# A change to a kernel

A Trainium2 kernel in Tile. Each change is traced through the code before it is run; then its result is given, and at the end why.

## The inputs

From the reference program:

~~~python
kernel_name = 'mk_adaln_ffn_d2_seqx_r4_dd6d52'
~~~

The reference program's inputs, by name, type and shape:

~~~text
x: float32 [128, 64, 1024]
cond_128: float32 [128, 128]
fside_S_0: float32 [64]
L0_cond_W0: float32 [128, 128]
L0_cond_b0: float32 [128]
L0_cond_W1: float32 [128, 128]
L0_cond_b1: float32 [128]
L0_cond_W2: float32 [128, 8]
L0_cond_b2: float32 [8]
L0_cond_weight: float32 [8, 64, 64, 1]
L0_cond_bias_k: float32 [8, 64]
L0_ffn_A: float32 [1024, 128]
L0_ffn_B: float32 [1024, 128]
L0_ffn_bias: float32 [1024]
L1_cond_weight: float32 [64, 16, 9]
L1_cond_c_weight: float32 [64, 128]
L1_ffn_W_up: float32 [1024, 1024]
L1_ffn_gate_w: float32 [4, 1024]
L1_ffn_expert_bias: float32 [4]
L1_ffn_lora_A: float32 [4, 8, 1024]
L1_ffn_lora_B: float32 [4, 1024, 8]
~~~

## The kernel

This version passes the check below.

~~~python
from contextlib import ExitStack
import numpy as np
import concourse.bass as bass
import concourse.tile as tile
from concourse import mybir
from concourse.masks import make_identity
from concourse._compat import with_exitstack
F32 = mybir.dt.float32
AF = mybir.ActivationFunctionType
ALU = mybir.AluOpType
AX = mybir.AxisListType
PSUM = bass.MemoryType.PSUM
P = 128
NB, CH, L = 128, 64, 1024
NPAIR = NB // 2
GP = 2
NG = NPAIR // GP
NC = L // P
Q = 8
GC = 16
NGC = CH // GC
BG = 2 * NGC
PAD = 4
E, R = 4, 8
ER = E * R
GL = E + ER
COLS = ((0, 340), (340, 342), (682, 342))
NX = 3
NBD = 3
FIRST = 4
PK = tuple(np.cumsum([0, P, P, 1, 1, P, 8, 8, CH, CH, E]).tolist())
@with_exitstack
def block(ctx: ExitStack, tc: tile.TileContext, a: dict, out: bass.AP):
    nc = tc.nc
    const = ctx.enter_context(tc.tile_pool(name="const", bufs=1))
    xpool = ctx.enter_context(tc.tile_pool(name="xpool", bufs=7))
    xtp = ctx.enter_context(tc.tile_pool(name="xtp", bufs=4))
    ps = ctx.enter_context(tc.tile_pool(name="ps", bufs=4, space=PSUM))
    psb = ctx.enter_context(tc.tile_pool(name="psb", bufs=1, space=PSUM))
    ps1 = ctx.enter_context(tc.tile_pool(name="ps1", bufs=1, space=PSUM))
    xbp = ctx.enter_context(tc.tile_pool(name="xbp", bufs=2))
    x1d = ctx.enter_context(tc.tile_pool(name="x1d", bufs=NX, space=bass.MemoryType.DRAM))
    bcp = ctx.enter_context(tc.tile_pool(name="bcp", bufs=3))
    z0p = ctx.enter_context(tc.tile_pool(name="z0p", bufs=2))
    cvp = ctx.enter_context(tc.tile_pool(name="cvp", bufs=1))
    ytp = ctx.enter_context(tc.tile_pool(name="ytp", bufs=2))
    sp = ctx.enter_context(tc.tile_pool(name="sp", bufs=2))
    dram = ctx.enter_context(tc.tile_pool(name="dram", bufs=1, space=bass.MemoryType.DRAM))
    ET = mybir.EngineType
    ctx.enter_context(tc.manual_schedule(engines={ET.PE, ET.Pool, ET.SP, ET.Activation, ET.DVE}))
    def bank(name):
        return ps.tile([P, 512], F32, tag="bank", name=name)
    def loaded(name, shape, src=None, pool=const, eng=nc.sync):
        t = pool.tile(shape, F32, tag=name, name=name)
        eng.dma_start(t, a[name] if src is None else src)
        return t
    ident = const.tile([P, P], F32, name="ident")
    make_identity(nc, ident)
    xs, xts, bds, bcs = {}, {}, {}, {}
    def load_x(pr, eng=nc.gpsimd):
        xts[pr] = xtp.tile([P, NC, P], F32, tag="xt", name=f"xt{pr}")
        xs[pr] = xpool.tile([P, L], F32, tag="x", name=f"x{pr}")
        eng.dma_start(xts[pr], a["xt"][pr])
        eng.dma_start(xs[pr], a["x"][pr])
    BD = []
    for i in range(NBD):
        t = const.tile([P, GP, 2, CH], F32, name=f"bd{i}")
        nc.vector.memset(t, 0.0)
        BD.append(t)
    pk = const.tile([P, PK[-1]], F32, name="pk")
    nc.sync.dma_start(pk[:, : PK[4]], a["pk"][:, : PK[4]])
    nc.sync.dma_start(pk[:, PK[4] :], a["pk"][:, PK[4] :])
    condT, w0, b0, b1, w1, w2, b2, cwT, fs, ebias = (pk[:, f:t] for f, t in zip(PK, PK[1:]))
    warm = const.tile([P, 1], F32, name="warm")
    nc.vector.memset(warm, 0.0)
    nc.scalar.activation(warm, warm, AF.Gelu)
    bk = loaded("bias_k", [8, CH])
    bt = loaded("B", [P, NC, P])
    load_x(0, nc.sync)
    at = loaded("AT", [P, L])
    wk = loaded("wk", [P, 8, 2, CH], eng=nc.scalar)
    fbias = loaded("ffn_bias", [P, L], a["ffn_bias"].unsqueeze(0).partition_broadcast(P), eng=nc.scalar)
    wups = []
    def load_wup(k, eng):
        first, n = COLS[k]
        cols = slice(first + GL if k else 0, first + GL + n)
        wups.append(const.tile([P, NC, cols.stop - cols.start], F32, name=f"wup{k}"))
        eng.dma_start(wups[k], a["wup"][:, :, cols])
    X = []
    for i in range(NX):
        t = cvp.tile([P, BG, P + 1], F32, tag=f"X{i}", name=f"X{i}")
        nc.gpsimd.memset(t[0 : P // 2, :, 0:1], 0.0)
        nc.gpsimd.memset(t[P // 2 : P, :, P : P + 1], 0.0)
        X.append(t)
    att = const.tile([P, 4, 32], F32, name="att")
    nc.gpsimd.memset(att, 0.0)
    ones = const.tile([P, P], F32, name="ones")
    nc.gpsimd.memset(ones, 1.0)
    rank = const.tile([P, E], F32, name="rank")
    for e in range(E):
        nc.gpsimd.memset(rank[:, e : e + 1], float(E - e))
    sel = const.tile([P, FIRST, CH, 2], F32, name="sel")
    nc.vector.tensor_copy(
        sel,
        ident[:, : 2 * FIRST].rearrange("p (t b) -> p t b", b=2).unsqueeze(2).to_broadcast([P, FIRST, CH, 2]),
    )
    aggd = dram.tile([NB, CH, CH], F32, name="aggd")
    smalld = dram.tile([NB, 2, CH], F32, name="smalld")
    def load_cond(g):
        if g * GP >= FIRST:
            bds[g] = BD[g % NBD]
            for b in range(2):
                nc.sync.dma_start(
                    bds[g].rearrange("(r two) t b o -> two r t b o", two=2)[b, :, :, b, :],
                    aggd.rearrange("(t two) r o -> two r t o", two=2)[b, :, g * GP : (g + 1) * GP],
                )
        bcs[g] = bcp.tile([P, GP, 2, 2, CH], F32, tag="bc", name=f"bc{g}")
        nc.sync.dma_start(
            bcs[g].rearrange("p t b k o -> p (t b k o)"),
            smalld[2 * g * GP : 2 * (g + 1) * GP]
            .rearrange("b k o -> (b k o)")
            .unsqueeze(0)
            .partition_broadcast(P),
        )
    def mlp(w, h, b, name):
        p = bank(f"p{name}")
        nc.tensor.matmul(p[:, :NB], w, h, start=True, stop=True)
        o = const.tile([P, NB], F32, tag=name, name=name)
        nc.scalar.activation(o, p[:, :NB], AF.Gelu, bias=b)
        return o
    def condition():
        h = mlp(w1, mlp(w0, condT, b0, "h0"), b1, "h1")
        p = bank("plogit")
        nc.tensor.matmul(p[:, :8], h, w2, start=True, stop=True)
        lg = const.tile([P, 8], F32, name="lg0")
        nc.vector.tensor_tensor(lg, p[:, :8], b2, ALU.add)
        nmx = const.tile([P, 1], F32, name="nmx")
        nc.vector.tensor_reduce(nmx, lg, AX.X, ALU.max, negate=True)
        ex = const.tile([P, 8], F32, name="ex")
        nc.scalar.activation(ex, lg, AF.Exp, bias=nmx)
        sm = const.tile([P, 1], F32, name="sm")
        nc.vector.tensor_reduce(sm, ex, AX.X, ALU.add)
        rs = const.tile([P, 1], F32, name="rs")
        nc.vector.reciprocal(rs, sm)
        nc.vector.tensor_scalar(att[:, :, :8], ex.unsqueeze(1).to_broadcast([P, 4, 8]), rs, None, ALU.mult)
    def turn_att():
        p = bank("pattT")
        nc.tensor.transpose(p[:, :P], att.rearrange("p j k -> p (j k)"), ident)
        nc.scalar.copy(attT, p[:, :P])
    bred = const.tile([P, P], F32, name="bred")
    def b_sums():
        p = bank("pbsum")
        nc.tensor.matmul(p[:8, :P], ones[:, :8], bred, start=True, stop=True)
        nc.tensor.matmul(p[:, P : P + 1], bred, ones[:, :1], start=True, stop=True)
        nc.scalar.copy(bs8, p[:8, :P])
        nc.scalar.copy(bsum, p[:, P : P + 1])
    attx, bdx, mv = {}, {}, {}
    def own_att(pr):
        p = bank(f"pattx{pr}")
        nc.tensor.matmul(p[:, :8], sel[:, pr].rearrange("p o b -> p (o b)"), att[:, 0, :8], start=True, stop=True)
        attx[pr] = const.tile([P, 8], F32, name=f"attx{pr}")
        nc.vector.tensor_copy(attx[pr], p[:, :8])
    def own_bias(pr):
        mv[pr] = const.tile([8, 2, CH], F32, name=f"mv{pr}")
        for b in range(2):
            nc.scalar.activation(mv[pr][:, b], bk, AF.Copy, scale=attT[:8, 2 * pr + b : 2 * pr + b + 1])
    def own_bd(pr):
        bdx[pr] = const.tile([P, 2, CH], F32, name=f"bdx{pr}")
        for k in range(8):
            w = attx[pr][:, k : k + 1]
            if k == 0:
                nc.vector.tensor_scalar(bdx[pr], wk[:, k], w, None, ALU.mult)
            else:
                nc.vector.scalar_tensor_tensor(bdx[pr], wk[:, k], w, bdx[pr], ALU.mult, ALU.add)
    bs8 = const.tile([8, P], F32, name="bs8")
    attT = const.tile([P, NB], F32, name="attT")
    bsum = const.tile([P, 1], F32, name="bsum")
    def condition_rest():
        p = bank("psmall")
        nc.tensor.matmul(p[:, :CH], attT[:8, :], bk, start=True, stop=True)
        nc.tensor.matmul(p[:, CH : 2 * CH], condT, cwT, start=True, stop=True)
        small = const.tile([NB, 2, CH], F32, name="small")
        nc.scalar.copy(small[:, 0], p[:, :CH])
        nc.vector.tensor_tensor(small[:, 1], p[:, CH : 2 * CH], fs, ALU.add)
        return small
    def agg_all():
        agg = const.tile([NB, 4, 2, 512], F32, name="agg")
        for h in range(2):
            ps4 = [bank(f"pagg{h}_{j}") for j in range(4)]
            for j in range(4):
                rows = slice(32 * j, 32 * (j + 1))
                nc.tensor.matmul(ps4[j], attT[rows, :], wa[rows, h], start=True, stop=True)
            for j in range(4):
                if j % 2:
                    nc.scalar.copy(agg[:, j, h], ps4[j])
                else:
                    nc.vector.tensor_copy(agg[:, j, h], ps4[j])
        nc.sync.dma_start(aggd.rearrange("b i o -> b (i o)"), agg.rearrange("b j h n -> b (j h n)"))
    xbs, z0s, yts, opened = {}, {}, {}, {}
    def layer0_in(pr):
        xt = xts.pop(pr)
        pxb = bank(f"pxb{pr}")
        for c in range(NC):
            nc.tensor.matmul(pxb[:, :P], xt[:, c, :], bt[:, c, :], start=(c == 0), stop=(c == NC - 1))
        xb = xbp.tile([P, P], F32, tag="xb", name=f"xb{pr}")
        nc.scalar.copy(xb, pxb[:, :P])
        xbs[pr] = xb
    def layer0_mix(pr):
        g, t = pr // GP, pr % GP
        own = pr < FIRST
        pz = bank(f"pz{pr}")
        bd = bdx[pr] if own else bds[g][:, t]
        nc.tensor.matmul(pz[:, :P], xbs.pop(pr), bd.rearrange("p b o -> p (b o)"), start=True, stop=not own)
        z0 = z0p.tile([P, P], F32, tag="z0", name=f"z0_{pr}")
        to = z0.rearrange("k (o b) -> k b o", b=2)
        pzv = pz[:, :P].rearrange("k (b o) -> k b o", b=2)
        if own:
            nc.tensor.matmul(pz[:, :P], bs8, mv[pr].rearrange("k b o -> k (b o)"), start=False, stop=True)
            nc.scalar.copy(to, pzv)
        else:
            nc.vector.scalar_tensor_tensor(to, bcs[g][:, t, :, 0, :], bsum, pzv, ALU.mult, ALU.add)
        z0s[pr] = z0
    def layer0_out(pr, cond=None):
        x, z0 = xs[pr], z0s.pop(pr)
        xt = X[pr % NX]
        d = x1d.tile([Q, P, P], F32, tag="x1d", name=f"x1d{pr}")
        dv = d.rearrange("q (c g) m -> (q c) g m", g=BG)
        h = P // 2
        for hf in range(2):
            cols = slice(hf * 512, (hf + 1) * 512)
            qs = slice(hf * Q // 2, (hf + 1) * Q // 2)
            pd = bank(f"pd{pr}_{hf}")
            nc.tensor.matmul(pd, z0, at[:, cols], start=True, stop=True)
            nc.vector.tensor_tensor(x[:, cols], pd, x[:, cols], ALU.add)
            nc.sync.dma_start(
                d[qs].rearrange("q r m -> r q m"), x[:, cols].rearrange("r (q m) -> r q m", m=P)
            )
        if cond is not None:
            nc.sync.dma_start(smalld, cond)
        nc.sync.dma_start(xt[h:, :, :P], dv[:h])
        nc.sync.dma_start(xt[:h, :, 1 : P + 1], dv[h:])
    def conv(pr, batches=(0, 1)):
        xt = X[pr % NX]
        if 0 in batches:
            yts[pr] = ytp.tile([P, Q, P], F32, tag="yt", name=f"yt{pr}")
        yt = yts[pr]
        for b in batches:
            pc = bank(f"pc{pr}_{b}")
            for g in range(NGC):
                for s in range(2):
                    nc.tensor.matmul(
                        pc[:, g * P : (g + 1) * P],
                        xt[:, 2 * g + b, s : s + P],
                        ws[:, g, s, :],
                        start=(s == 0),
                        stop=(s == 1),
                    )
            nc.vector.tensor_tensor(
                yt.rearrange("m q (o g two) -> m two g q o", two=2, g=NGC)[:, b],
                pc.rearrange("m (g q o) -> m g q o", g=NGC, q=Q),
                bcs[pr // GP][:, pr % GP, b, 1, :]
                .rearrange("m (g o) -> m g o", g=NGC)
                .unsqueeze(2)
                .to_broadcast([P, NGC, Q, GC]),
                ALU.add,
            )
    def ffn_bank(pr, k):
        x, yt = xs[pr], yts[pr]
        first, n = COLS[k]
        of = GL if k == 0 else 0
        if k == 0:
            opened[pr] = [
                psb.tile([P, 512], F32, tag="base0", name=f"pb0_{pr}"),
                psb.tile([P, 2, 512], F32, tag="base", name=f"pb{pr}"),
            ]
        pb = opened[pr][0] if k == 0 else opened[pr][1][:, k - 1]
        for c in range(NC):
            nc.tensor.matmul(
                pb[:, : of + n], yt[:, c, :], wups[k][:, c], start=(c == 0), stop=(c == NC - 1 and k == 0)
            )
        if k:
            return
        lg = sp.tile([P, E], F32, tag="lg", name=f"lg{pr}")
        nc.vector.tensor_tensor(lg, pb[:, :E], ebias, ALU.add)
        mx = sp.tile([P, 1], F32, tag="mx", name=f"mx{pr}")
        nc.vector.tensor_reduce(mx, lg, AX.X, ALU.max)
        sc = sp.tile([P, E], F32, tag="sc", name=f"sc{pr}")
        nc.vector.scalar_tensor_tensor(sc, lg, mx, rank, ALU.is_equal, ALU.mult)
        ms = sp.tile([P, 1], F32, tag="ms", name=f"ms{pr}")
        nc.vector.tensor_reduce(ms, sc, AX.X, ALU.max)
        oh = sp.tile([P, E], F32, tag="oh", name=f"oh{pr}")
        nc.vector.tensor_scalar(oh, sc, ms, None, ALU.is_equal)
        zm = sp.tile([P, 3, E, R], F32, tag="zm", name=f"zm{pr}")
        for j in range(3):
            nc.vector.tensor_tensor(
                zm[:, j],
                pb[:, E:GL].rearrange("p (e r) -> p e r", e=E),
                oh.unsqueeze(2).to_broadcast([P, E, R]),
                ALU.mult,
            )
        nc.vector.tensor_tensor(x[:, :n], pb[:, GL : GL + n], x[:, :n], ALU.add)
        opened[pr].append(zm)
    def ffn_turn(pr):
        zm = opened[pr].pop()
        pzt = ps1.tile([3 * ER, P], F32, tag="zt", name=f"pzt{pr}")
        nc.tensor.transpose(pzt, zm.rearrange("p k e r -> p (k e r)"), ident)
        zt = sp.tile([3 * ER, P], F32, tag="zts", name=f"zt{pr}")
        nc.scalar.copy(zt, pzt)
        opened[pr].append(zt)
    def ffn_out(pr):
        x = xs.pop(pr)
        _, pb, zt = opened.pop(pr)
        del yts[pr]
        pl = bank(f"pl{pr}")
        for k, (first, n) in enumerate(COLS):
            rows = slice(k * ER, (k + 1) * ER)
            to = pb[:, k - 1, :n] if k else pl[:, :n]
            nc.tensor.matmul(to, zt[rows, :], lb[rows, :n], start=(k == 0), stop=True)
        n = COLS[0][1]
        nc.vector.tensor_tensor(x[:, :n], pl[:, :n], x[:, :n], ALU.add)
        xv = x[:, n:].rearrange("p (k c) -> p k c", k=2)
        nc.vector.tensor_tensor(xv, pb[:, :, : COLS[1][1]], xv, ALU.add)
        nc.sync.dma_start(out[pr], x)
    def add_fbias(pr, eng):
        eng.tensor_tensor(xs[pr], xs[pr], fbias, ALU.add)
    condition()
    nc.vector.tensor_reduce(bred, bt.rearrange("p c k -> p k c"), AX.X, ALU.add)
    ws = loaded("ws", [P, NGC, 2, P], eng=nc.scalar)
    own_att(0)
    turn_att()
    own_bias(0)
    layer0_in(0)
    b_sums()
    own_bd(0)
    add_fbias(0, nc.vector)
    layer0_mix(0)
    load_wup(0, nc.scalar)
    small = condition_rest()
    layer0_out(0, small)
    load_cond(0)
    load_wup(1, nc.sync)
    load_x(1, nc.sync)
    load_wup(2, nc.sync)
    lb = loaded("lb", [3 * ER, COLS[1][1]])
    for pr in range(1, FIRST):
        own_att(pr)
        own_bias(pr)
        own_bd(pr)
    add_fbias(1, nc.gpsimd)
    load_x(2)
    load_x(3)
    wa = loaded("wa", [P, 2, 512], eng=nc.gpsimd)
    conv(0)
    for pr in range(NPAIR):
        ahead, more = pr + 2, pr + 1 < NPAIR
        if pr + 4 < NPAIR:
            load_x(pr + 4)
        if pr % GP == 0 and pr + GP < NPAIR and pr:
            load_cond(pr // GP + 1)
        if ahead < NPAIR:
            add_fbias(ahead, nc.gpsimd)
        ffn_bank(pr, 0)
        if pr == 0:
            layer0_in(1)
            layer0_mix(1)
            layer0_out(1)
            load_cond(1)
        ffn_bank(pr, 1)
        ffn_turn(pr)
        ffn_bank(pr, 2)
        ffn_out(pr)
        if pr == 1:
            agg_all()
        if ahead < NPAIR:
            layer0_in(ahead)
        if more:
            conv(pr + 1, (0,))
        if ahead < NPAIR:
            layer0_mix(ahead)
        if more:
            conv(pr + 1, (1,))
        if ahead < NPAIR:
            layer0_out(ahead)
def _by_rows(v):
    v = v.reshape(2, NGC, GC, *v.shape[2:])
    return np.moveaxis(v, (2, 1, 0), (0, 1, 2)).reshape(P, *v.shape[3:])
def _by_channel(w, axis):
    return np.take(w, np.arange(CH).reshape(NGC, GC).T.ravel(), axis)
def _phased(w):
    return w.reshape(*w.shape[:-1], P, Q).swapaxes(-1, -2).reshape(w.shape)
def _rows(w):
    n = w.shape[0]
    return _phased(w).T.reshape(Q, P, n).transpose(1, 0, 2)
def _banks(w):
    n = COLS[1][1]
    return np.concatenate([np.pad(w[:, f : f + k], ((0, 0), (0, n - k))) for f, k in COLS])
def _taps(w):
    ws = np.zeros((Q, GC, NGC, 2, Q, GC), w.dtype)
    for g in range(NGC):
        own = w[g * GC : (g + 1) * GC]
        for s in range(2):
            for p in range(Q):
                for q in range(Q):
                    k = Q * s + p - q
                    if 0 <= k < w.shape[2]:
                        ws[p, :, g, s, q, :] = own[:, :, k].T
    return ws.reshape(P, NGC, 2, P)
def kernel(**inputs):
    import concourse.bacc as bacc
    from concourse.bass_utils import run_bass_kernel_spmd
    i = {k: np.asarray(v) for k, v in inputs.items()}
    x = _phased(np.stack([_by_rows(i["x"][2 * t : 2 * t + 2]) for t in range(NPAIR)]))
    w = _by_channel(_by_channel(i["L0_cond_weight"][..., 0], 1), 2).transpose(2, 0, 1)[..., None]
    lora_a = i["L1_ffn_lora_A"].reshape(ER, L)
    arrays = {
        "x": x,
        "xt": x.reshape(NPAIR, P, NC, P).transpose(0, 3, 2, 1),
        "pk": np.concatenate(
            [
                i["cond_128"].T,
                i["L0_cond_W0"],
                i["L0_cond_b0"][:, None],
                i["L0_cond_b1"][:, None],
                i["L0_cond_W1"],
                i["L0_cond_W2"],
                np.tile(i["L0_cond_b2"], (P, 1)),
                i["L1_cond_c_weight"].T,
                np.tile(i["fside_S_0"], (P, 1)),
                np.tile(i["L1_ffn_expert_bias"], (P, 1)),
            ],
            1,
        ),
        "wk": np.stack(
            [np.pad(w, ((0, 0),) * 3 + ((b, 1 - b),)) for b in range(2)], 1
        ).reshape(P, 8, CH, 2).swapaxes(2, 3),
        "wa": np.pad(
            w[..., 0].swapaxes(0, 1).reshape(8, 4, 1024).swapaxes(0, 1), ((0, 0), (0, 24), (0, 0))
        ).reshape(P, 2, 512),
        "bias_k": _by_channel(i["L0_cond_bias_k"], 1),
        "AT": _phased(i["L0_ffn_A"].T),
        "B": _rows(i["L0_ffn_B"].T),
        "ffn_bias": _phased(i["L0_ffn_bias"]),
        "ws": _taps(i["L1_cond_weight"]),
        "wup": np.concatenate(
            [_rows(np.concatenate([i["L1_ffn_gate_w"], lora_a])), _phased(_rows(i["L1_ffn_W_up"]))], -1
        ),
        "lb": _banks(_phased(i["L1_ffn_lora_B"].transpose(0, 2, 1).reshape(ER, L))),
    }
    arrays = {k: np.ascontiguousarray(v) for k, v in arrays.items()}
    nc = bacc.Bacc("TRN2", target_bir_lowering=False, num_devices=1)
    aps = {
        k: nc.dram_tensor(f"in_{k}", v.shape, mybir.dt.from_np(v.dtype), kind="ExternalInput").ap()
        for k, v in arrays.items()
    }
    out = nc.dram_tensor("out", (NPAIR, P, L), F32, kind="ExternalOutput").ap()
    with tile.TileContext(nc) as tc:
        block(tc, aps, out)
    r = run_bass_kernel_spmd(nc, [{f"in_{k}": v for k, v in arrays.items()}], core_ids=[0])
    got = r.results[0]["out"].reshape(NPAIR, GC, NGC, 2, Q, P)
    return np.ascontiguousarray(got.transpose(0, 3, 2, 1, 5, 4)).reshape(NB, CH, L)
~~~

## The check

Each version is built for the chip and then run in the instruction-level simulator with its race detector on. The run must end, and the outputs must be finite and agree with the reference within bounds. A version can fail by a data race, a semaphore race, a deadlock, NaN or inf, wrong values, a read of memory that it has not written, or a refusal by the build. The simulator fills memory that was never written with NaN and refuses most reads of bytes that still belong to an earlier tile. Tile gives a tile its slot at its first write; tiles of one tag take their slots in the order in which the code first writes them, while other ready work may be reordered; a deadlock over slots is found when the kernel is built. The race detector takes semaphore waits and drains, with what follows from them, as order. Queue order serves between TensorE's matmuls and transposes, except in the row-tile case below; on another engine it does not order a compute instruction's write after an earlier compute instruction's read, whatever the distance. It also counts as data races, when nothing orders them, two engines on one PSUM bank and 32-partition quadrant, reads included; two matmuls from different row tiles of one tiling mode into one bank and quadrant; and two Pool instructions in which different Q7 cores both read or both write the same 16 partitions, the cores being counted from each operand's start partition. A wait on an engine's compute instruction covers its earlier compute instructions. Most reads of SBUF or PSUM bytes last written under another tensor's name are refused, padding included.

## Change 1, to the kernel above

~~~diff
--- before.py
+++ after.py
@@ -24,20 +24,21 @@
 E, R = 4, 8
 ER = E * R
 GL = E + ER
-COLS = ((0, 340), (340, 342), (682, 342))
+HC = NC // 2
+N = 512
+GT = 64
 NX = 3
 NBD = 3
-FIRST = 4
+FIRST = 6
 PK = tuple(np.cumsum([0, P, P, 1, 1, P, 8, 8, CH, CH, E]).tolist())
 @with_exitstack
 def block(ctx: ExitStack, tc: tile.TileContext, a: dict, out: bass.AP):
     nc = tc.nc
     const = ctx.enter_context(tc.tile_pool(name="const", bufs=1))
-    xpool = ctx.enter_context(tc.tile_pool(name="xpool", bufs=7))
-    xtp = ctx.enter_context(tc.tile_pool(name="xtp", bufs=4))
+    xpool = ctx.enter_context(tc.tile_pool(name="xpool", bufs=8))
+    xtp = ctx.enter_context(tc.tile_pool(name="xtp", bufs=3))
     ps = ctx.enter_context(tc.tile_pool(name="ps", bufs=4, space=PSUM))
     psb = ctx.enter_context(tc.tile_pool(name="psb", bufs=1, space=PSUM))
-    ps1 = ctx.enter_context(tc.tile_pool(name="ps1", bufs=1, space=PSUM))
     xbp = ctx.enter_context(tc.tile_pool(name="xbp", bufs=2))
     x1d = ctx.enter_context(tc.tile_pool(name="x1d", bufs=NX, space=bass.MemoryType.DRAM))
     bcp = ctx.enter_context(tc.tile_pool(name="bcp", bufs=3))
@@ -45,13 +46,15 @@
     cvp = ctx.enter_context(tc.tile_pool(name="cvp", bufs=1))
     ytp = ctx.enter_context(tc.tile_pool(name="ytp", bufs=2))
     sp = ctx.enter_context(tc.tile_pool(name="sp", bufs=2))
+    sums = ctx.enter_context(tc.tile_pool(name="sums", bufs=1))
+    tmp = ctx.enter_context(tc.tile_pool(name="tmp", bufs=1))
     dram = ctx.enter_context(tc.tile_pool(name="dram", bufs=1, space=bass.MemoryType.DRAM))
     ET = mybir.EngineType
     ctx.enter_context(tc.manual_schedule(engines={ET.PE, ET.Pool, ET.SP, ET.Activation, ET.DVE}))
     def bank(name):
         return ps.tile([P, 512], F32, tag="bank", name=name)
-    def loaded(name, shape, src=None, pool=const, eng=nc.sync):
-        t = pool.tile(shape, F32, tag=name, name=name)
+    def loaded(name, shape, src=None, tag=None, eng=nc.sync):
+        t = const.tile(shape, F32, tag=tag or name, name=name)
         eng.dma_start(t, a[name] if src is None else src)
         return t
     ident = const.tile([P, P], F32, name="ident")
@@ -80,12 +83,20 @@
     at = loaded("AT", [P, L])
     wk = loaded("wk", [P, 8, 2, CH], eng=nc.scalar)
     fbias = loaded("ffn_bias", [P, L], a["ffn_bias"].unsqueeze(0).partition_broadcast(P), eng=nc.scalar)
-    wups = []
-    def load_wup(k, eng):
-        first, n = COLS[k]
-        cols = slice(first + GL if k else 0, first + GL + n)
-        wups.append(const.tile([P, NC, cols.stop - cols.start], F32, name=f"wup{k}"))
-        eng.dma_start(wups[k], a["wup"][:, :, cols])
+    W = {}
+    def load_w(name, eng):
+        pool = tmp if name == "12" else const
+        W[name] = pool.tile([P, HC, N], F32, tag="tmp" if name == "12" else f"w{name}", name=f"w{name}")
+        eng.dma_start(W[name], a[f"w{name}"])
+    def w_sums():
+        for name, x, y, op in (
+            ("T1", "12", "11", ALU.subtract),
+            ("T2", "22", "T1", ALU.subtract),
+            ("T3", "22", "12", ALU.subtract),
+            ("-T4", "21", "T2", ALU.subtract),
+        ):
+            W[name] = const.tile([P, HC, N], F32, name=f"w{name}")
+            nc.vector.tensor_tensor(W[name], W[x], W[y], op)
     X = []
     for i in range(NX):
         t = cvp.tile([P, BG, P + 1], F32, tag=f"X{i}", name=f"X{i}")
@@ -104,6 +115,8 @@
         sel,
         ident[:, : 2 * FIRST].rearrange("p (t b) -> p t b", b=2).unsqueeze(2).to_broadcast([P, FIRST, CH, 2]),
     )
+    fold = const.tile([P, GL], F32, name="fold")
+    nc.vector.tensor_tensor(fold, ident[:, :GL], ident[:, GT : GT + GL], ALU.add)
     aggd = dram.tile([NB, CH, CH], F32, name="aggd")
     smalld = dram.tile([NB, 2, CH], F32, name="smalld")
     def load_cond(g):
@@ -184,18 +197,20 @@
         nc.vector.tensor_tensor(small[:, 1], p[:, CH : 2 * CH], fs, ALU.add)
         return small
     def agg_all():
-        agg = const.tile([NB, 4, 2, 512], F32, name="agg")
         for h in range(2):
+            agg = tmp.tile([NB, 4, 512], F32, tag="tmp", name=f"agg{h}")
             ps4 = [bank(f"pagg{h}_{j}") for j in range(4)]
             for j in range(4):
                 rows = slice(32 * j, 32 * (j + 1))
                 nc.tensor.matmul(ps4[j], attT[rows, :], wa[rows, h], start=True, stop=True)
             for j in range(4):
                 if j % 2:
-                    nc.scalar.copy(agg[:, j, h], ps4[j])
+                    nc.scalar.copy(agg[:, j], ps4[j])
                 else:
-                    nc.vector.tensor_copy(agg[:, j, h], ps4[j])
-        nc.sync.dma_start(aggd.rearrange("b i o -> b (i o)"), agg.rearrange("b j h n -> b (j h n)"))
+                    nc.vector.tensor_copy(agg[:, j], ps4[j])
+            nc.sync.dma_start(
+                aggd.rearrange("b i o -> b (i o)").rearrange("b (j h n) -> h b j n", j=4, h=2)[h], agg
+            )
     xbs, z0s, yts, opened = {}, {}, {}, {}
     def layer0_in(pr):
         xt = xts.pop(pr)
@@ -241,9 +256,9 @@
         nc.sync.dma_start(xt[:h, :, 1 : P + 1], dv[h:])
     def conv(pr, batches=(0, 1)):
         xt = X[pr % NX]
-        if 0 in batches:
-            yts[pr] = ytp.tile([P, Q, P], F32, tag="yt", name=f"yt{pr}")
-        yt = yts[pr]
+        if pr % 2 == 0 and 0 in batches:
+            yts[pr // 2] = ytp.tile([P, Q, 2, P], F32, tag="yt", name=f"yt{pr // 2}")
+        yt = yts[pr // 2][:, :, pr % 2]
         for b in batches:
             pc = bank(f"pc{pr}_{b}")
             for g in range(NGC):
@@ -264,65 +279,119 @@
                 .to_broadcast([P, NGC, Q, GC]),
                 ALU.add,
             )
-    def ffn_bank(pr, k):
-        x, yt = xs[pr], yts[pr]
-        first, n = COLS[k]
-        of = GL if k == 0 else 0
-        if k == 0:
-            opened[pr] = [
-                psb.tile([P, 512], F32, tag="base0", name=f"pb0_{pr}"),
-                psb.tile([P, 2, 512], F32, tag="base", name=f"pb{pr}"),
-            ]
-        pb = opened[pr][0] if k == 0 else opened[pr][1][:, k - 1]
+    def product(to, yt, w, first=True):
+        for c in range(HC):
+            nc.tensor.matmul(
+                to, yt[:, c], w[:, c], start=first and c == 0, stop=c == HC - 1, skip_group_check=not first
+            )
+    def halves(d):
+        yt = yts[d]
+        return [[yt[:, h * HC : (h + 1) * HC, t] for h in range(2)] for t in range(2)]
+    def ffn_a(d):
+        opened[d] = [psb.tile([P, N], F32, tag=f"pb{i}", name=f"pb{i}_{d}") for i in range(4)]
+        product(opened[d][0], halves(d)[0][0], W["11"])
+        v = sums.tile([P, N], F32, tag="v", name=f"v{d}")
+        nc.scalar.copy(v, opened[d][0])
+        return v
+    def ffn_sums(d):
+        (a0, a1), (b0, b1) = halves(d)
+        s = [sums.tile([P, HC, P], F32, tag=f"s{i}", name=f"s{i}_{d}") for i in range(4)]
+        nc.gpsimd.tensor_tensor(s[0], b0, b1, ALU.add)
+        nc.gpsimd.tensor_tensor(s[1], s[0], a0, ALU.subtract)
+        nc.gpsimd.tensor_tensor(s[2], a0, b0, ALU.subtract)
+        nc.gpsimd.tensor_tensor(s[3], a1, s[1], ALU.subtract)
+        return s
+    def gate_in(d):
+        yt = yts[d]
+        pg = bank(f"pg{d}")
         for c in range(NC):
+            rows = slice(c % 2 * GT, (c % 2 + 1) * GT)
             nc.tensor.matmul(
-                pb[:, : of + n], yt[:, c, :], wups[k][:, c], start=(c == 0), stop=(c == NC - 1 and k == 0)
+                pg[rows, : 2 * P],
+                gl[:, c, :],
+                yt[:, c].rearrange("p t r -> p (t r)"),
+                start=c < 2,
+                stop=c >= NC - 2,
             )
-        if k:
-            return
-        lg = sp.tile([P, E], F32, tag="lg", name=f"lg{pr}")
-        nc.vector.tensor_tensor(lg, pb[:, :E], ebias, ALU.add)
-        mx = sp.tile([P, 1], F32, tag="mx", name=f"mx{pr}")
+        zg = sp.tile([P, 2, P], F32, tag="zg", name=f"zg{d}")
+        nc.scalar.copy(zg.rearrange("p t r -> p (t r)"), pg[:, : 2 * P])
+        return zg
+    def gate(d, zg):
+        pt = bank(f"pgt{d}")
+        for t in range(2):
+            nc.tensor.matmul(pt[:, t * GL : (t + 1) * GL], zg[:, t], fold, start=True, stop=True)
+        pv = pt[:, : 2 * GL].rearrange("p (t c) -> p t c", t=2)
+        lg = sp.tile([P, 2, E], F32, tag="lg", name=f"lg{d}")
+        nc.vector.tensor_tensor(lg, pv[:, :, :E], ebias.unsqueeze(1).to_broadcast([P, 2, E]), ALU.add)
+        mx = sp.tile([P, 2], F32, tag="mx", name=f"mx{d}")
         nc.vector.tensor_reduce(mx, lg, AX.X, ALU.max)
-        sc = sp.tile([P, E], F32, tag="sc", name=f"sc{pr}")
-        nc.vector.scalar_tensor_tensor(sc, lg, mx, rank, ALU.is_equal, ALU.mult)
-        ms = sp.tile([P, 1], F32, tag="ms", name=f"ms{pr}")
+        sc = sp.tile([P, 2, E], F32, tag="sc", name=f"sc{d}")
+        nc.vector.tensor_tensor(sc, lg, mx.unsqueeze(2).to_broadcast([P, 2, E]), ALU.is_equal)
+        nc.vector.tensor_tensor(sc, sc, rank.unsqueeze(1).to_broadcast([P, 2, E]), ALU.mult)
+        ms = sp.tile([P, 2], F32, tag="ms", name=f"ms{d}")
         nc.vector.tensor_reduce(ms, sc, AX.X, ALU.max)
-        oh = sp.tile([P, E], F32, tag="oh", name=f"oh{pr}")
-        nc.vector.tensor_scalar(oh, sc, ms, None, ALU.is_equal)
-        zm = sp.tile([P, 3, E, R], F32, tag="zm", name=f"zm{pr}")
-        for j in range(3):
+        oh = sp.tile([P, 2, E], F32, tag="oh", name=f"oh{d}")
+        nc.vector.tensor_tensor(oh, sc, ms.unsqueeze(2).to_broadcast([P, 2, E]), ALU.is_equal)
+        zm = sp.tile([P, 2, 2, E, R], F32, tag="zm", name=f"zm{d}")
+        for h in range(2):
             nc.vector.tensor_tensor(
-                zm[:, j],
-                pb[:, E:GL].rearrange("p (e r) -> p e r", e=E),
-                oh.unsqueeze(2).to_broadcast([P, E, R]),
+                zm[:, :, h],
+                pv[:, :, E:].rearrange("p t (e r) -> p t e r", e=E),
+                oh.unsqueeze(3).to_broadcast([P, 2, E, R]),
                 ALU.mult,
             )
-        nc.vector.tensor_tensor(x[:, :n], pb[:, GL : GL + n], x[:, :n], ALU.add)
-        opened[pr].append(zm)
-    def ffn_turn(pr):
-        zm = opened[pr].pop()
-        pzt = ps1.tile([3 * ER, P], F32, tag="zt", name=f"pzt{pr}")
-        nc.tensor.transpose(pzt, zm.rearrange("p k e r -> p (k e r)"), ident)
-        zt = sp.tile([3 * ER, P], F32, tag="zts", name=f"zt{pr}")
-        nc.scalar.copy(zt, pzt)
-        opened[pr].append(zt)
-    def ffn_out(pr):
-        x = xs.pop(pr)
-        _, pb, zt = opened.pop(pr)
-        del yts[pr]
-        pl = bank(f"pl{pr}")
-        for k, (first, n) in enumerate(COLS):
-            rows = slice(k * ER, (k + 1) * ER)
-            to = pb[:, k - 1, :n] if k else pl[:, :n]
-            nc.tensor.matmul(to, zt[rows, :], lb[rows, :n], start=(k == 0), stop=True)
-        n = COLS[0][1]
-        nc.vector.tensor_tensor(x[:, :n], pl[:, :n], x[:, :n], ALU.add)
-        xv = x[:, n:].rearrange("p (k c) -> p k c", k=2)
-        nc.vector.tensor_tensor(xv, pb[:, :, : COLS[1][1]], xv, ALU.add)
-        nc.sync.dma_start(out[pr], x)
+        return zm
+    def turn(d, zm):
+        p = bank(f"pzt{d}")
+        nc.tensor.transpose(p[:, :P], zm.rearrange("p t h e r -> p (t h e r)"), ident)
+        zt = sp.tile([P, P], F32, tag="zt", name=f"zt{d}")
+        nc.scalar.copy(zt, p[:, :P])
+        return zt
+    def ffn(d, v, s):
+        (a0, a1), (b0, b1) = halves(d)
+        p = opened.pop(d)
+        xa, xb = xs.pop(2 * d), xs.pop(2 * d + 1)
+        lo, hi = slice(0, N), slice(N, L)
+        zg = gate_in(d)
+        product(p[0], a1, W["21"], False)
+        product(p[1], s[1], W["T2"])
+        u2 = sums.tile([P, N], F32, tag="u2", name=f"u2_{d}")
+        nc.vector.tensor_tensor(u2, p[1], v, ALU.add)
+        zm = gate(d, zg)
+        product(p[2], s[2], W["T3"])
+        u3 = sums.tile([P, N], F32, tag="u3", name=f"u3_{d}")
+        nc.vector.tensor_tensor(u3, p[2], u2, ALU.add)
+        nc.gpsimd.tensor_tensor(xa[:, hi], xa[:, hi], u2, ALU.add)
+        nc.gpsimd.tensor_tensor(xb[:, lo], xb[:, lo], u2, ALU.add)
+        nc.gpsimd.tensor_tensor(xb[:, hi], xb[:, hi], u3, ALU.add)
+        zt = turn(d, zm)
+        product(p[3], s[0], W["T1"])
+        nc.vector.tensor_tensor(xb[:, hi], p[3], xb[:, hi], ALU.add)
+        product(p[2], b1, W["-T4"], False)
+        product(p[3], s[3], W["22"], False)
+        del yts[d]
+        last = bank(f"pl{d}")
+        for j, to in enumerate((p[0], p[3], p[2], last)):
+            rows = slice(j * ER, (j + 1) * ER)
+            nc.tensor.matmul(to, zt[rows, :], lb[rows, :], start=j == 3, stop=True, skip_group_check=j < 3)
+        for x, cols, part in ((xa, lo, p[0]), (xa, hi, p[3]), (xb, lo, p[2]), (xb, hi, last)):
+            nc.vector.tensor_tensor(x[:, cols], part, x[:, cols], ALU.add)
+            if part is p[3]:
+                nc.sync.dma_start(out[2 * d], xa)
+        nc.sync.dma_start(out[2 * d + 1], xb)
     def add_fbias(pr, eng):
         eng.tensor_tensor(xs[pr], xs[pr], fbias, ALU.add)
+    def layer0(pr, conved=None):
+        if pr < NPAIR:
+            layer0_in(pr)
+        if conved is not None:
+            conv(conved, (0,))
+        if pr < NPAIR:
+            layer0_mix(pr)
+        if conved is not None:
+            conv(conved, (1,))
+        if pr < NPAIR:
+            layer0_out(pr)
     condition()
     nc.vector.tensor_reduce(bred, bt.rearrange("p c k -> p k c"), AX.X, ALU.add)
     ws = loaded("ws", [P, NGC, 2, P], eng=nc.scalar)
@@ -334,53 +403,53 @@
     own_bd(0)
     add_fbias(0, nc.vector)
     layer0_mix(0)
-    load_wup(0, nc.scalar)
+    load_w("11", nc.scalar)
     small = condition_rest()
     layer0_out(0, small)
     load_cond(0)
-    load_wup(1, nc.sync)
     load_x(1, nc.sync)
-    load_wup(2, nc.sync)
-    lb = loaded("lb", [3 * ER, COLS[1][1]])
+    load_w("21", nc.sync)
+    load_x(2, nc.sync)
+    gl = loaded("gl", [P, NC, GT])
+    load_w("22", nc.sync)
+    load_w("12", nc.sync)
+    lb = loaded("lb", [P, N])
     for pr in range(1, FIRST):
         own_att(pr)
         own_bias(pr)
         own_bd(pr)
     add_fbias(1, nc.gpsimd)
-    load_x(2)
+    add_fbias(2, nc.gpsimd)
     load_x(3)
-    wa = loaded("wa", [P, 2, 512], eng=nc.gpsimd)
+    add_fbias(3, nc.gpsimd)
     conv(0)
-    for pr in range(NPAIR):
-        ahead, more = pr + 2, pr + 1 < NPAIR
-        if pr + 4 < NPAIR:
-            load_x(pr + 4)
-        if pr % GP == 0 and pr + GP < NPAIR and pr:
-            load_cond(pr // GP + 1)
-        if ahead < NPAIR:
-            add_fbias(ahead, nc.gpsimd)
-        ffn_bank(pr, 0)
-        if pr == 0:
-            layer0_in(1)
-            layer0_mix(1)
-            layer0_out(1)
-            load_cond(1)
-        ffn_bank(pr, 1)
-        ffn_turn(pr)
-        ffn_bank(pr, 2)
-        ffn_out(pr)
-        if pr == 1:
+    v = ffn_a(0)
+    layer0(1)
+    load_cond(1)
+    layer0(2)
+    conv(1)
+    layer0(3)
+    w_sums()
+    load_x(4)
+    load_x(5)
+    wa = loaded("wa", [P, 2, 512], tag="wk", eng=nc.gpsimd)
+    for d in range(NPAIR // 2):
+        pairs = [pr for pr in (2 * d + 4, 2 * d + 5) if pr < NPAIR]
+        if d:
+            v = ffn_a(d)
+        s = ffn_sums(d)
+        if pairs:
+            load_cond(d + 2)
+        for pr in pairs:
+            if pr + 2 < NPAIR:
+                load_x(pr + 2)
+            add_fbias(pr, nc.gpsimd)
+        ffn(d, v, s)
+        if d == 0:
             agg_all()
-        if ahead < NPAIR:
-            layer0_in(ahead)
-        if more:
-            conv(pr + 1, (0,))
-        if ahead < NPAIR:
-            layer0_mix(ahead)
-        if more:
-            conv(pr + 1, (1,))
-        if ahead < NPAIR:
-            layer0_out(ahead)
+        for t in range(2):
+            if 2 * d + 2 < NPAIR:
+                layer0(2 * d + 4 + t, 2 * d + 2 + t)
 def _by_rows(v):
     v = v.reshape(2, NGC, GC, *v.shape[2:])
     return np.moveaxis(v, (2, 1, 0), (0, 1, 2)).reshape(P, *v.shape[3:])
@@ -391,9 +460,6 @@
 def _rows(w):
     n = w.shape[0]
     return _phased(w).T.reshape(Q, P, n).transpose(1, 0, 2)
-def _banks(w):
-    n = COLS[1][1]
-    return np.concatenate([np.pad(w[:, f : f + k], ((0, 0), (0, n - k))) for f, k in COLS])
 def _taps(w):
     ws = np.zeros((Q, GC, NGC, 2, Q, GC), w.dtype)
     for g in range(NGC):
@@ -411,6 +477,8 @@
     i = {k: np.asarray(v) for k, v in inputs.items()}
     x = _phased(np.stack([_by_rows(i["x"][2 * t : 2 * t + 2]) for t in range(NPAIR)]))
     w = _by_channel(_by_channel(i["L0_cond_weight"][..., 0], 1), 2).transpose(2, 0, 1)[..., None]
+    wup = _phased(_rows(i["L1_ffn_W_up"]))
+    lora_b = _phased(i["L1_ffn_lora_B"].transpose(0, 2, 1).reshape(ER, L))
     lora_a = i["L1_ffn_lora_A"].reshape(ER, L)
     arrays = {
         "x": x,
@@ -441,10 +509,13 @@
         "B": _rows(i["L0_ffn_B"].T),
         "ffn_bias": _phased(i["L0_ffn_bias"]),
         "ws": _taps(i["L1_cond_weight"]),
-        "wup": np.concatenate(
-            [_rows(np.concatenate([i["L1_ffn_gate_w"], lora_a])), _phased(_rows(i["L1_ffn_W_up"]))], -1
-        ),
-        "lb": _banks(_phased(i["L1_ffn_lora_B"].transpose(0, 2, 1).reshape(ER, L))),
+        "gl": np.pad(_rows(np.concatenate([i["L1_ffn_gate_w"], lora_a])), ((0, 0), (0, 0), (0, GT - GL))),
+        **{
+            f"w{h + 1}{k + 1}": wup[:, h * HC : (h + 1) * HC, k * N : (k + 1) * N]
+            for h in range(2)
+            for k in range(2)
+        },
+        "lb": np.concatenate([lora_b[:, :N], lora_b[:, N:]] * 2),
     }
     arrays = {k: np.ascontiguousarray(v) for k, v in arrays.items()}
     nc = bacc.Bacc("TRN2", target_bir_lowering=False, num_devices=1)
~~~

### Trace

1. Hunks, in the diff's order.
 - Constants: `COLS` goes; `HC = 4`, `N = 512`, `GT = 64`; `FIRST` 4 to 6 (sizes `sel`, `attx`, `mv`, `bdx`).
 - Pools: `xpool` 7 to 8, `xtp` 4 to 3, `ps1` gone, `sums` and `tmp` new with one slot per tag.
 - `loaded` takes a tag; `wa` uses tag "wk".
 - `load_w` and `w_sums`: seven [P, 4, 512] weight tiles in `const`, `w12` in `tmp`.
 - `fold`: a [P, 36] sum of two identity slices.
 - `agg_all`: two `agg` tiles in tag "tmp", two stores.
 - `conv`: `yt` holds two pairs, [P, 8, 2, 128].
 - FFN: seven products over four `psb` banks, a gate over column tiles, LoRA by four row tiles.
 - `layer0` wrapper, a new prologue and a loop over double pairs `d` of 0..31.
 - Host: `gl`, `w11`..`w22`, `lb` stacked to 128 rows.

2. PSUM space. `ps` has four banks, and `pb0`..`pb3` with one slot each make four more: eight of eight banks, so it fits.

3. SBUF space, bytes per partition.
 - `const`: ident 512, bd 3072, pk 2144, warm 32, bias_k 256, B + AT + wk/wa + ffn_bias 16384, weights 7 × 8192 = 57344, att and ones 1024, rank 32, sel 3072, fold 160, h0 and h1 1024, the softmax smalls 160, bred 512, attx 192, mv 3072, bdx 3072, bs8 + attT + bsum 1056, small 512, ws 4096, gl and lb 4096. Sum 101824.
 - Others: xpool 32768, xtp 12288, xbp 1024, bcp 6144, z0p 1024, cvp 12384, ytp 16384, sp 4416, sums 14336, tmp 8192. Sum 108960.
 - Total 210784, against the roughly 208 KiB (212992) that the Trainium skill's SBUF page leaves after the descriptor scratch. About 2 KiB is spare, so no refusal follows from it.

4. Are the seven products right? With S1 = b0+b1, S2 = S1−a0, S3 = a0−b0, S4 = a1−S2, and T1 = 12−11, T2 = 22−T1, T3 = 22−12, −T4 = 21−T2:
 - `p[0]` = a0·W11 + a1·W21, which is xa low.
 - u2 = a0·W11 + S2·T2 and u3 = u2 + S3·T3.
 - xa high gets u2 + S1·T1 + S4·W22; xb low gets u2 + S3·T3 + b1·(−T4); xb high gets u3 + S1·T1.
 These are the Winograd sums, so the algebra holds. `lb` rows low, high, low, high match `zm` order (t, h) and the targets `(p[0], p[3], p[2], last)`.

5. Do the reopened banks add? `start=first and c == 0` is false for `first=False`. The Trainium skill's PSUM page says that a matmul without `first_mm` adds where the bit is set, and each bank's bits were set by its own full-width product. The reads between (`v`, `u3`, the `xb` high add) change no bits. LoRA uses four row tiles in four different banks, so no two row tiles share a bank.

6. Gate. `gl[:, c, :]` gives M = 64 into rows 0:64 or 64:128, and `start=c < 2` opens each half's quadrants once. All 128 partitions of `pg` are written before the `zg` copy. `fold` adds rows c and 64+c through the PE. The second `start=True` in `pt` clears bits only; nothing there accumulates.

7. `tmp` and "wk" reuse. `w12` is last read in `w_sums`, before `agg0`. `agg1` waits for `agg0`'s store, which is earlier. `wa` waits for `own_bd(5)`, also earlier. None of these waits points forward in the code.

8. `xpool`: at `d`, x tiles 2d..2d+5 are live and `load_x(2d+6)`, `load_x(2d+7)` make eight. Eight slots, so this holds at d = 0, at d = 1 (x0 and x1 gone after `ffn(0)`) and at d = 28, the last with loads.

9. `xtp`, three slots: does every first write find a slot freed by earlier code?
 - Prologue: xt0 is consumed by `layer0_in(0)` before `load_x(1)`. Then xt1, xt2, xt3 fill three slots. `layer0(1)`, `layer0(2)`, `layer0(3)` free them before `load_x(4)` and `load_x(5)`. Two are live on entering the loop.
 - d = 0: `pairs` = [4, 5]. `load_x(6)` makes xt4, xt5, xt6: three. `load_x(7)` needs a fourth.
 - The only reader of xt4 is `layer0_in(4)`, at `xt = xts.pop(pr)`, reached through `layer0(2 * d + 4 + t, 2 * d + 2 + t)`, after `ffn(0)` and `agg_all()`.
 So xt7's first write waits on code that comes later.

10. Does that wait close into a cycle? `load_x(7)` takes the default `eng=nc.gpsimd`, so the wait sits on the Pool queue; the Trainium skill's DMA page says that semaphore waits happen on the issuing sequencer, before dispatch.
 - Behind it on Pool, in `ffn(0)`: `nc.gpsimd.tensor_tensor(xb[:, hi], xb[:, hi], u3, ALU.add)`.
 - DVE: `nc.vector.tensor_tensor(xb[:, hi], p[3], xb[:, hi], ALU.add)` needs that Pool result.
 - PE: `product(p[3], s[3], W["22"], False)` rewrites `p[3]` and must follow that DVE read.
 - PE: `layer0_in(4)` comes after that product in code order.
 So Pool waits on PE `layer0_in(4)`, which waits on PE `product(p[3], s[3], ...)`, then DVE, then Pool.

11. Could reordering break it? `tc.manual_schedule(engines={ET.PE, ET.Pool, ET.SP, ET.Activation, ET.DVE})` names all five engines, which reads as keeping each in code order; its body is not printed. If work could move, hoisting `layer0_in(4)` on PE, or the adds past the DMA on Pool, would undo the cycle. The old code never tested this: with four `xtp` slots, pr = 0 held xt1..xt4 and later trips held three.

12. Is d = 0 special? At d = 1, xt6 and xt7 are live and xt8, xt9 are asked for before `layer0_in(6)`: again four on three slots. The shortage recurs every trip through d = 28.

13. Weighing. Algebra, PSUM, space and the other tags close. The fault that remains is the fourth `xt` tile on a three-slot tag, with its release behind PE work that depends on later Pool work. The forecast is a deadlock over `xtp` slots, found when the kernel is built, at `load_x(7)` in the first trip. The residual doubt is how freely the scheduler may move work under `manual_schedule`.

Verdict before the run: it deadlocks (chance of passing: 17 in 100).

### Result

The version deadlocked.

~~~text
DeadlockException: Deadlock detected!
Tile xt7_518 (needed by I-520, InstDMACopy from kernel.py::66) is waiting for a slot of tag 'xt' of pool 'xtp' (bufs=3); all of that tag's slots are held by xt4_493, xt5_497, xt6_513.
If the tiles on a line above must be live at the same time, raise bufs= for their tag or give some of them another tag.
  line 527, in kernel: with tile.TileContext(nc) as tc:
~~~

## Trying a fix

Steps 9 and 10 found this fault: xt7_518 is the fourth tile on tag 'xt' (bufs=3), with xt4_493, xt5_497 and xt6_513 holding the slots; I-520 is its load. Step 3's spare of about 2 KiB cannot hold another 4096-byte slot, so the odd load moves behind `layer0_in`.

~~~diff
--- before.py
+++ after.py
@@ -442,5 +442,5 @@
             load_cond(d + 2)
         for pr in pairs:
-            if pr + 2 < NPAIR:
+            if pr % 2 == 0 and pr + 2 < NPAIR:
                 load_x(pr + 2)
             add_fbias(pr, nc.gpsimd)
@@ -451,4 +451,6 @@
             if 2 * d + 2 < NPAIR:
                 layer0(2 * d + 4 + t, 2 * d + 2 + t)
+            if t == 0 and 2 * d + 7 < NPAIR:
+                load_x(2 * d + 7)
 def _by_rows(v):
     v = v.reshape(2, NGC, GC, *v.shape[2:])
~~~

At d = 0 `load_x(6)` takes the free slot, and `load_x(7)` follows `layer0_in(4)`, whose Pool inputs are all earlier. Each trip peaks at three xt tiles and eight x tiles; d = 28 loads 62 and 63. `add_fbias(7)` runs a trip later. Space is unchanged. The remaining risk is a numeric or race fault in the new FFN that the build never reached. Chance of passing: 82 in 100.

The patched version passed the check.

The run confirms that placing the odd pair's load behind `layer0_in` closes the slot deadlock, and the FFN passes with it; the patched version was not run on a chip. It cures the fault, giving up that load's issue ahead of `ffn`. By the count in step 8, moving only the `xt` half should also do, since `xpool` has eight slots; that was not tried. The forecast's "Each trip peaks at three xt tiles and eight x tiles" is false: x peaks at seven, and the last trips load nothing.

## Why change 1 failed

The message shows the first half of the rule that decides it: a new tile waits for a slot held by its tag. The other half follows from queue order, where `manual_schedule` keeps an engine in code order: there a wait that only later code can end is safe only if that code needs nothing queued behind the waiting instruction. Before the change `xtp` had four slots and each trip loaded one pair, so no load waited on its own trip's `layer0_in`. The cycle itself is likely, read from the code.

On a chip. The build stops while the instructions are being ordered, so no program exists and nothing reaches a chip.

The trace in hindsight. Step 9 decided it by counting the fourth request, and step 10 gave the likely cycle. The space sum in step 3 recounts to 210784, leaving about 2 KiB under about 208 KiB, with each tile padded to 32 bytes, a guess at the allocator. Step 11 rested on the unprinted body of `manual_schedule`; the result shows that no reordering released a slot in time. The patched version shows that three slots are enough once the second load of a trip follows the first `layer0` call.

To carry over. When a change cuts a tag's `bufs` or has a trip load more of its tiles, count the tiles live at each first write, and check that the instruction freeing the needed slot does not depend on work queued behind the waiting load.
